# A change to a kernel

A Trainium2 kernel in raw Bass. Each change is traced through the code before it is run; then its result is given, and at the end why.

## The inputs

The reference program's inputs, by name, type and shape:

~~~text
x: float32 [8, 256, 256]
ctx_2048: float32 [8, 64, 256]
mask_Bx1xSxS2_ff0: float32 [8, 1, 256, 64]
mask_BxS2_ik0: int32 [8, 64]
L0_xattn_Wq: float32 [256, 256]
L0_xattn_bq: float32 [256]
L0_xattn_Wk: float32 [256, 64]
L0_xattn_bk: float32 [64]
L0_xattn_Wv: float32 [256, 64]
L0_xattn_bv: float32 [64]
L0_xattn_Wo: float32 [256, 256]
L0_xattn_bo: float32 [256]
L0_xattn_gamma: float32 [256]
L0_xattn_beta: float32 [256]
L1_xattn_q_w: float32 [256, 256]
L1_xattn_q_b: float32 [256]
L1_xattn_kv_w: float32 [256, 512]
L1_xattn_kv_b: float32 [512]
L1_xattn_out_w: float32 [256, 256]
L1_xattn_out_b: float32 [256]
L1_xattn_postnorm_w: float32 [256]
L1_xattn_mlp_w1: float32 [256, 1024]
L1_xattn_mlp_b1: float32 [1024]
L1_xattn_mlp_w2: float32 [1024, 256]
L1_xattn_mlp_b2: float32 [256]
L2_xattn_w_q: float32 [256, 256]
L2_xattn_w_k: float32 [256, 256]
L2_xattn_w_v: float32 [256, 256]
L2_xattn_w_o: float32 [256, 256]
L2_xattn_alpha: float32 []
L3_xattn_ln1_scale: float32 [256]
L3_xattn_ln1_offset: float32 [256]
L3_xattn_wq1: float32 [256, 2048]
L3_xattn_bq1: float32 [2048]
L3_xattn_wk1: float32 [256, 2048]
L3_xattn_bk1: float32 [2048]
L3_xattn_wv1: float32 [256, 2048]
L3_xattn_bv1: float32 [2048]
L3_xattn_wo1: float32 [2048, 256]
L3_xattn_bo1: float32 [256]
L3_xattn_bias_k1: float32 [1, 1, 16, 128]
L3_xattn_bias_v1: float32 [1, 1, 16, 128]
L3_xattn_ln2_scale: float32 [256]
L3_xattn_ln2_offset: float32 [256]
L3_xattn_wq2: float32 [256, 2048]
L3_xattn_bq2: float32 [2048]
L3_xattn_wk2: float32 [256, 2048]
L3_xattn_bk2: float32 [2048]
L3_xattn_wv2: float32 [256, 2048]
L3_xattn_bv2: float32 [2048]
L3_xattn_wo2: float32 [2048, 256]
L3_xattn_bo2: float32 [256]
L3_xattn_bias_k2: float32 [1, 1, 16, 128]
L3_xattn_bias_v2: float32 [1, 1, 16, 128]
L3_xattn_ln_mlp_scale: float32 [256]
L3_xattn_ln_mlp_offset: float32 [256]
L3_xattn_w_fc1: float32 [256, 1024]
L3_xattn_b_fc1: float32 [1024]
L3_xattn_w_fc2: float32 [1024, 256]
L3_xattn_b_fc2: float32 [256]
~~~

## The kernel

This version passes the check below. Parts that the changes do not touch are left out, as marked.

~~~python
from contextlib import ExitStack
import numpy as np
import concourse.bass as bass
from concourse import mybir
F32 = mybir.dt.float32
I32 = mybir.dt.int32
F32R = mybir.dt.float32r
BF16 = mybir.dt.bfloat16
ALU = mybir.AluOpType
ACT = mybir.ActivationFunctionType
X = mybir.AxisListType.X
PARTS = ((0, 0), (0, 1), (1, 0))
# ... lines 13 to 18 left out
P = 128
D = 256
KT = D // P
B = 8
S = 256
SC = 64
# ... lines 25 to 27 left out
C = B * SC
# ... lines 29 to 44 left out
H3, D3 = 16, 128
# ... lines 46 to 48 left out
BUNS = 3
# ... lines 50 to 59 left out
FIRST = 2 * D
WQ, WO = FIRST, FIRST + D + 2
SPLIT = WO + D
BUN = SPLIT + 4
LN_ROW = D + 1
class Steps:
    def __init__(self, sem, name, steps):
        self.sem, self.steps, self.per, self.k = sem(name), list(steps), len(steps), 0
# ... lines 68 to 80 left out
        self.sem, self.per, self.seed = sem(name), per, per + 1
# ... lines 82 to 88 left out
        self.sem, self.per, self.seed = earlier.sem, per, earlier.end(iterations)
# ... lines 90 to 94 left out
def build(nc, io, out):
    ctx = ExitStack()
    with ctx:
        def sem(name):
            return ctx.enter_context(nc.semaphore(name))
        def sb(name, shape, dt=F32, where=ctx):
            return where.enter_context(nc.sbuf_tensor(name, shape, dt))
        ps = ctx.enter_context(nc.psum_tensor("ps", [P, 8, 512], F32))
        xr = sb("xr", [P, NQ, D])
        cT = sb("cT", [P, KT, C])
# ... lines 105 to 139 left out
        qp0 = [sb(f"qp0_{n}", [P, KT, S], F32R, where=l0) for n in ("high", "low")]
        kp0 = [sb(f"kp0_{n}", [P, KT, 4 * SC], F32R, where=l0) for n in ("high", "low")]
# ... lines 142 to 174 left out
        tc1 = sb("tc1", [P, KT, C], where=l1p)
        pc1 = sb("pc1", [P, 3, KT, C], BF16, where=l1p)
# ... lines 177 to 183 left out
        def mlp_tiles(m, raw_a, raw_b, where):
            part = lambda name, shape: [sb(f"{name}{m}_{c}", shape, F32R, where=where) for c in ("high", "low")]
# ... lines 186 to 197 left out
        k2 = xT[:, 0, 0:KT * C].rearrange("p (k b n) -> p k b n", k=KT, b=B)
        v2 = sb("v2", [SC, B, D], where=mlp1)
# ... lines 200 to 204 left out
        t2 = sb("t2", [P, KT, C], where=mlp1)
# ... lines 206 to 208 left out
        late = ExitStack()
        g3 = sb("g3", [P, KT, B, KEYS3], where=late)
        v3 = sb("v3", [P, B, HP, D], where=late)
        hn = [sb(f"hn{t}", [P, D], where=late) for t in range(2)]
        st3 = sb("st3", [P, 6], where=late)
# ... lines 214 to 239 stand in the diff
        m3 = mlp_tiles(3, bun_m3[:, 0:KT * F].rearrange("p (k f) -> p k f", k=KT),
                       bun_m3[:, KT * F:].rearrange("p (f d) -> p f d", f=FT), fin)
        xc3 = sb("xc3", [P, KT, CH], where=fin)
        hnm = [sb(f"hnm{t}", [P, D], where=fin) for t in range(2)]
        stm = sb("stm", [P, 6], where=fin)
# ... lines 245 to 248 left out
        dma_bun = [sem(f"loaded_heads_{t}") for t in range(BUNS)]
# ... lines 250 to 259 left out
        A0 = tallies("l0_act", own_act, q_high=1, heads_out=4, weights=4, high=4, heads_turned=2, normed_turned=2, normalised=2)
        D0t = tallies("l0_dve", own_dve, q_low=1, masked=4, maxima=4, inverse=2, heads=2, sums=2, stats=2,
                      mean=2, eps=2, normed=2)
        G0s = tallies("l0_pool", own_pool, k_high=1, k_low=1, shifted=4, root=2, scaled=2, rows=2, bias=2)
# ... lines 264 to 269 left out
        G1 = tallies("l1_pool", own_pool, k_ctx_rest=1, k_ctx_mid=1, k_ctx_low=1, rows=2, values_zero=2, values_ones=2, q_rest=1, k_rest=1, q_mid=1, k_mid=1, q_low=1, k_low=1, values=1,
                     mask=1, bias=1, root=1)
# ... lines 272 to 282 left out
        DM[0].update(mlp_counts(G1, B, first=("k_ctx_rest", QC), rows=("k_ctx_mid", QC)))
        GM = [mlp_counts(G1, B, x_low=("q_low", 1), wb_low=("k_low", 4), root=("root", QC), xb=("bias", QC))]
        for of, steps in ((EM, dict(up=FT, down=QC, turned=QC)), (AM, dict(gelu=FT, h_high=FT, xc=QC, wa_high=4)),
                          (DM, dict(h_low=FT, wa_low=4, wb_high=4, x_high=1, stats=QC, mean=QC, eps=QC, normed=QC, first=QC, rows=QC)),
                          (GM, dict(x_low=1, wb_low=4, root=QC, xb=QC))):
            turns = lambda k: 1 if k in ("wa_high", "wa_low", "wb_high", "wb_low") else NCH
            of.append({k: LaterTally(of[0][k], turns(k) if k not in ("turned", "xc", "stats", "mean", "eps", "normed", "root") else 0, per)
# ... lines 290 to 296 left out
        DH = counting_on(D0t, out="q_low", offset="masked", centred="normed", small="maxima", bias_sum="eps", differences="mean",
                         ctx_low="stats", scaled="sums")
        DH.update(tallies("heads_dve", own_dve, keys=1, values=1))
        AH = counting_on(A0, scores="heads_turned", out="normed_turned")
        AH["rounded"], AH["own_high"] = LaterTally(A0["weights"], B, 2), LaterTally(A0["high"], B, 2)
        AH["ctx_high"] = Tally(sem, "heads_act_ctx_high", 1, own_act)
        GH = dict(first_columns=LaterTally(G0s["k_high"], B, 1), low=LaterTally(G0s["shifted"], B, 2))
        dma_ln = sem("loaded_ln_rows")
        E3 = tallies("attn_pe", own_pe, normed=2, scores=2, turned_a=2, turned_b=2, out=2)
        D3t = tallies("attn_dve", own_dve, stats=2, mean=2, eps=2, normed=2, max=2, floor=2, shifted=2, sum=2, inverse=2, rows=2)
        A3 = tallies("attn_act", own_act, normed=2, weights=2, copied_a=2, copied_b=2)
        G3 = tallies("attn_pool", own_pool, root=2, bias=2, weights=2)
        def attn_end(t, a):
            return t.end((a + 1) * B)
# ... lines 311 to 377 left out
        def _(sp):
            sp.dma_start(cT[:, :, :], io["ctxT"]).then_inc(dma_c, 16)
# ... lines 380 to 389 left out
            def wait(t, i, k=0):
                sp.wait_ge(t.sem, t.at(i, k))
                settle(sp)
# ... lines 393 to 452 left out
            sp.dma_start(so3[:, :], io["ln_rows"][0, :].partition_broadcast(P)).then_inc(dma_ln, 16)
            for m in range(2 * H3):
                if m >= BUNS:
                    wait(GH["low"], m - BUNS, 1)
                    wait(DH["bias_sum"], m - BUNS)
                sp.dma_start(bun[m % BUNS], io[f"heads{m // H3}"][m % H3, :, :]).then_inc(dma_bun[m % BUNS], 16)
                if m == H3 + BUNS - 1:
                    sp.dma_start(so3[:, :], io["ln_rows"][1, :].partition_broadcast(P)).then_inc(dma_ln, 16)
            wait(GH["low"], 2 * H3 - 1, 1)
            wait(DH["bias_sum"], 2 * H3 - 1)
# ... lines 463 to 470 left out
        def _(pe):
# ... lines 472 to 492 left out
            def wait(t, i, k=0):
                pe.wait_ge(t.sem, t.at(i, k))
# ... lines 495 to 519 left out
            def turn0(i, u):
                wait(A0["weights"], i, u)
                wait(A0["high"], i, u - 1)
# ... lines 523 to 529 left out
            def values0(i, u):
                wait(A0["high"], i, u)
# ... lines 532 to 811 left out
            def mlp_down(m, w, i, first):
# ... lines 813 to 815 left out
                for f in range(FT):
# ... lines 817 to 821 left out
                    if m == 0:
                        for move, k in step2(i, FT * (first // 2) + f):
                            move2(move, k)
                    for t in tiles:
                        high, low = (h[:, f, t * P:(t + 1) * P] for h in w["h"])
                        mm(ps[:, 2 + t, :], high, w["wb"][:, f, :, :].rearrange("p c d -> p (c d)"), start=f == 0, stop=False)
                        last = mm(ps[:, 2 + t, 0:D], low, w["wb"][:, f, 0, :], start=False, stop=f == FT - 1)
                        if f == FT - 1:
                            last.then_inc(EM[m]["down"].sem, 1)
            def mlp_products(m, w):
                for i in range(NCH):
                    for f in range(FT):
                        mlp_up(m, w, i, f)
                        if m and i == 0 and f == 1:
                            pe.wait_ge(D3t["rows"].sem, attn_end(D3t["rows"], 1))
                            pe.wait_ge(A3["copied_b"].sem, attn_end(A3["copied_b"], 1))
# ... lines 838 to 844 left out
            def head_weights(m, part):
                w = (wh3, wl3)[part][m % 2]
                return dict(wk=w[:, 0:D].rearrange("p (k n) -> p k n", k=KT), wv=w[:, D:2 * D].rearrange("p (k n) -> p k n", k=KT),
                            wqT=w[:, WQ:WQ + D], wo=w[:, WO:SPLIT])
            def head_own(m, name, bank):
                wait(AH["rounded"], m, 0)
                wait(GH["low"], m, 0)
                wait(DH[name], m - 1)
                for n, (a, b) in enumerate(PARTS):
                    for kt in range(KT):
                        last = mm(ps[:, bank, :], head_weights(m, a)["w" + name[0]][:, kt, :], cp3[b][:, kt, :],
                                  start=n == 0 and kt == 0, stop=n == len(PARTS) - 1 and kt == KT - 1)
                last.then_inc(EH[name].sem, 1)
            def head_scores(m):
                wait(AH["rounded"], m, 1)
                wait(GH["low"], m, 1)
                wait(DH["keys"], m)
                wait(AH["scores"], m - 1)
# ... lines 863 to 867 left out
            def head_out(m):
                wait(DH["values"], m)
                wait(AH["out"], m - 1)
                wait(DH["out"], m - 1)
# ... lines 872 to 876 left out
            def bias_row(a):
                wait(DH["bias_sum"], (a + 1) * H3 - 1)
                mm(ps[:, 3, 0:D], const("minus_half").broadcast_to([P, P]), vs3[:, :], start=True, stop=True).then_inc(EH["rest"].sem, 1)
            def first_normed(a, k):
                wait(D3t["normed"], a * B, k)
                for kt in range(KT):
                    last = tr(ps[:, 2 * k, kt * P:(kt + 1) * P], hn[k][:, kt * P:(kt + 1) * P], ident)
                last.then_inc(E3["normed"].sem, 1)
# ... lines 885 to 892 stand in the diff
                    if m:
                        head_scores(m)
                    if m and m + 1 < end:
                        head_own(m + 1, "keys", 2)
                    if m + 1 == end:
# ... lines 898 to 904 left out
            wait(AH["ctx_high"], 0)
            wait(DH["ctx_low"], 0)
# ... lines 907 to 916 left out
            def attend(a):
                def wait(t, i, k):
                    pe.wait_ge(t.sem, t.at(i, k + a * B * t.per))
                def turn_normed(i, k, first=False):
                    wait(D3t["normed"], i, k)
                    wait(A3["normed"], i, k - 1)
                    if first:
                        for t in (DH["out"], AH["out"]):
                            pe.wait_ge(t.sem, t.end((a + 1) * H3))
# ... lines 926 to 932 left out
                def scores(i, k):
                    t, b = k % 2, i + k // 2
                    wait(A3["normed"], i, k)
                    wait(D3t["shifted"], i, k - 2)
                    for c in range(2):
                        for kt in range(KT):
                            last = mm(ps[:, 2 * t + c, :], hT[t][:, kt, :], g3[:, kt, bass.ds(b, 1), c * 512:(c + 1) * 512],
                                      start=kt == 0, stop=kt == KT - 1)
                    last.then_inc(E3["scores"].sem, 1)
                def turn(i, k):
                    t = k % 2
                    wait(G3["weights"], i, k)
# ... lines 945 to 951 left out
                def rows_out(i, k, half):
                    o = ps[:, 7, 0:D]
                    wait(A3["copied_" + "ab"[half]], i, k)
                    if half == 0:
                        wait(D3t["rows"], i, k - 1)
# ... lines 957 to 975 left out
                pe.wait_ge(D2["rows"].sem, D2["rows"].end(NQ))
                scores(0, 0)
                turn_normed(0, 2, first=True)
                pe.wait_ge(DH["small"].sem, DH["small"].end(a + 1))
# ... lines 980 to 984 left out
            for a in range(2):
                if a:
                    pe.wait_ge(D3t["rows"].sem, attn_end(D3t["rows"], 0))
                    pe.wait_ge(A3["copied_b"].sem, attn_end(A3["copied_b"], 0))
                heads_of(a)
                pe.wait_ge(AH["scores"].sem, AH["scores"].end((a + 1) * H3))
                attend(a)
            pe.wait_ge(D3t["shifted"].sem, attn_end(D3t["shifted"], 1))
            mlp_products(1, m3)
        @block.scalar
        def _(act):
# ... lines 996 to 1001 left out
            def wait(t, i, k=0):
                act.wait_ge(t.sem, t.at(i, k))
# ... lines 1004 to 1034 left out
            def turned0(i, u):
# ... lines 1036 to 1039 left out
                last.then_inc(A0["high"].sem, 1)
# ... lines 1041 to 1044 left out
            def normed0(i, c):
                wait(D0t["normed"], i, c)
                wait(E0["normed_turned"], i, c - 2)
                wait(G0s["scaled"], i, c - 2)
# ... lines 1049 to 1178 left out
            def mlp_gelu(m, w, loaded, func):
# ... lines 1180 to 1183 left out
                for i in range(NCH):
                    for f in range(FT):
                        wait(EM[m]["up"], i, f)
                        wait(DM[m]["h_low"], i, f - 2)
                        nc.scalar.activation(w["hf"][f % 2][:, :], ps[:, f % 2, :], func, bias=fvec(m, f)
# ... lines 1189 to 1194 left out
                    for h in range(0 if m else STEPS2):
                        for move, k in step2(i, h):
                            move2(move, k)
                        if i == 1 and h == 8:
                            context_high(0)
                        elif i == 2 and h in (4, 8, 12):
                            rounded(*((0, 0), (0, 1), (1, 0))[h // 4 - 1])
            def rounded(m, part):
                act.wait_ge(dma_bun[m % BUNS], 16 * (m // BUNS + 1))
                wait(EH["values" if part == 0 else "out"], m - 2)
                if part:
                    wait(DH["centred"], m)
                cols = slice(0, FIRST) if part == 0 else slice(FIRST, SPLIT)
                copy(wh3[m % 2][:, cols], bun[m % BUNS][:, cols]).then_inc(AH["rounded"].sem, 1)
            def own_high(m, name, bank, column, o):
                wait(EH[name], m)
                wait(DH["differences"], m)
                copy(o[:, :], ps[:, bank, :], bias=db3[m % 2][:, column:column + 1]).then_inc(AH["own_high"].sem, 1)
            def head_scores(m):
                h = m % H3
# ... lines 1215 to 1217 left out
                last.then_inc(AH["scores"].sem, 1)
            def head_out(m):
                h, t = m % H3, m % 2
                wait(EH["out"], m)
                copy(v3[HALF * t:HALF * (t + 1), 0:B:2, h // 2, :], ps[0:HALF, 6:8, :].rearrange("p k (c n) -> p (k c) n", c=2)
                     ).then_inc(AH["out"].sem, 1)
            def context_high(a):
                copy(cp3[0][:, :, :], cT[:, :, :]).then_inc(AH["ctx_high"].sem, 1)
# ... lines 1226 to 1228 left out
            for h in range(TAIL2):
# ... lines 1230 to 1235 left out
                elif h == 5:
                    rounded(1, 1)
            def first_normed(a, k):
                wait(E3["normed"], a * B, k)
                copy(hT[k][:, :, :], ps[:, 2 * k, 0:D].rearrange("p (k n) -> p k n", k=KT)).then_inc(A3["normed"].sem, 1)
# ... lines 1241 to 1249 stand in the diff
                for m in range(first, end):
                    if m and m + 1 < end:
                        rounded(m + 1, 1)
                    head_scores(m)
                    if m + 1 < end:
                        own_high(m + 1, "keys", 2, 0, kh[0])
                    if m + 2 < end:
                        rounded(m + 2, 0)
# ... lines 1258 to 1264 left out
            def attend(a):
                def wait(t, i, k):
                    act.wait_ge(t.sem, t.at(i, k + a * B * t.per))
                def normed(i, k):
                    wait(E3["normed"], i, k)
                    wait(E3["scores"], i, k - 2)
                    copy(hT[k % 2][:, :, :], ps[:, 6, 0:D].rearrange("p (k n) -> p k n", k=KT)).then_inc(A3["normed"].sem, 1)
                def weights(i, k):
                    wait(D3t["shifted"], i, k)
                    exp(p3[k % 2][:, :, :], p3[k % 2][:, :, :], scale=SCALE3).then_inc(A3["weights"].sem, 1)
                def copied(i, k):
                    wait(E3["out"], i, k - 1)
                    for half, name in ((0, "a"), (1, "b")):
                        wait(E3[f"turned_{name}"], i, k)
                        copy(pT3[half][:, :, :], ps[:, 4 + half, :].rearrange("p (k n) -> p k n", k=4)
                             ).then_inc(A3[f"copied_{name}"].sem, 1)
                def batch(i, left=NQ, first=False):
                    for k in range(2):
                        copied(i, k)
                        if first and k == 0:
                            weights(0, 1)
                        if k + 3 < left:
                            normed(i, k + 3)
                        for move, t in feed(a, i, k):
                            if move == "T":
# ... lines 1290 to 1295 stand in the diff
                                act.wait_ge(E3["scores"].sem, E3["scores"].at(B + 3, 1))
                                mlp_weights(1, m3, n)
                normed(0, 2)
                weights(0, 0)
                batch(0, first=True)
                for i in range(1, B - 2):
                    batch(i)
                batch(B - 2, left=4)
                batch(B - 1, left=2)
# ... lines 1305 to 1311 stand in the diff
                attend(a)
            mlp_gelu(1, m3, dma_m3, ACT.Gelu)
        @block.vector
        def _(dve):
            v = nc.vector
# ... lines 1317 to 1326 left out
            for mt in range(KT):
                for j in range(4):
                    last = v.tensor_scalar(kbd[:, mt, :, j * SC:(j + 1) * SC], ps[:, mt, :].rearrange("p (b k) -> p b k", b=B),
                                           pvec("L0_bk", mt), const("quarter", j), ALU.add, ALU.mult)
            last.then_inc(pdv.sem, pdv.did("k0"))
            def values0():
                dve.wait_ge(ppe.sem, ppe.now(0, "v0"))
                dve.wait_ge(ppo.sem, ppo.now(0, "zeros"))
                for hf in range(2):
                    v.tensor_scalar(vbd[:, :, hf, 0:D0], ps[:, 6, :].rearrange("p (g d) -> p g d", d=D0),
                                    const("half", hf), None, ALU.mult)
                    last = v.tensor_scalar(vbd[:, :, hf, D0:D0 + 1], ones[:, 0:B * G0].unsqueeze(2), const("half", hf), None, ALU.mult)
                last.then_inc(pdv.sem, pdv.did("v0"))
            def mask_row0():
                v.tensor_scalar(mask1[:, :], maski[:, :], 0.0, MASKED, ALU.is_equal, ALU.mult).then_inc(pdv.sem, pdv.did("m1"))
            def values_ctx1():
                dve.wait_ge(ppe.sem, ppe.now(0, "v1"))
                for e in range(2):
                    heads = vc1[:, :, :, :].rearrange("p b (g e r) d -> p (b g) e r d", e=2, r=2)[:, :, e]
                    v.tensor_scalar(heads[:, :, :, D1:D1 + 1],
                                    const("half", e).unsqueeze(2).unsqueeze(3).broadcast_to([P, B * H1 // 4, 2, 1]),
                                    1.0, None, ALU.mult)
                    last = v.tensor_scalar(heads[:, :, :, 0:D1],
                                           ps[:, 0:4, :].rearrange("p k (g e r d) -> p (k g) e r d", e=2, r=2, d=D1)[:, :, e],
                                           const("half", e), None, ALU.mult)
                last.then_inc(pdv.sem, pdv.did("v1"))
            def wait(t, i, k=0):
                dve.wait_ge(t.sem, t.at(i, k))
# ... lines 1355 to 1357 left out
            def queries0(i):
                wait(A0["q_high"], i)
                for mt in range(KT):
                    last = v.scalar_tensor_tensor(qp0[1][:, mt, :], ps[:, 7, mt * S:(mt + 1) * S], pvec("L0_bq", mt),
                                                  qp0[0][:, mt, :].bitcast(F32), ALU.add, ALU.subtract)
                last.then_inc(D0t["q_low"].sem, 1)
            def maxima0(i, u):
# ... lines 1365 to 1368 left out
                own(D0t["masked"], i, u, v.tensor_tensor(
                    p, ps[:, 2 * hf:2 * hf + 2, :].rearrange("p j (h k) -> p (j h) k", k=SC),
                    mask0[:, bass.ds(2 * i + t, 1), :].broadcast_to([P, H0 // 2, SC]), ALU.add))
                v.tensor_reduce(mx0[u][:, :], p, X, ALU.max).then_inc(D0t["maxima"].sem, 1)
            def sums0(i, c):
                wait(E0["projected"], i, c)
                wait(G0s["bias"], i, c)
# ... lines 1376 to 1380 left out
                v.tensor_scalar(mv0[c][:, 2:3], mv0[c][:, 1:2], EPS0, None, ALU.add).then_inc(D0t["eps"].sem, 1)
# ... lines 1382 to 1420 left out
            def heads_out1(i, t):
# ... lines 1422 to 1426 left out
                v.tensor_tensor(ao1[:, t, :].rearrange("p (h d) -> p h d", h=H1), av[:, :, 0:D1],
                                ri1[:, t, :].unsqueeze(2).broadcast_to([P, H1, D1]), ALU.mult).then_inc(D1t["heads"].sem, 1)
            def residual1(i):
                wait(E1["projected"], i)
                wait(G1["bias"], i)
# ... lines 1432 to 1436 left out
                v.tensor_scalar(ms1[:, 1, :], ms1[:, 0, :], 1.0 / D, EPS1, ALU.mult, ALU.add).then_inc(D1t["mean"].sem, 1)
# ... lines 1438 to 1444 left out
            def maxima_low1(i):
                wait(A1["max_high"], i)
                v.tensor_tensor(mp1[:, 1, :], ps[0:QT_B * H1, 7, 0:P], mp1[:, 0, :], ALU.subtract).then_inc(D1t["max_low"].sem, 1)
# ... lines 1448 to 1464 left out
            def mlp_normed(i, t):
# ... lines 1466 to 1470 left out
                v.tensor_scalar(mv[:, 2:3], mv[:, 1:2], EPS3, None, ALU.add).then_inc(DM[1]["eps"].sem, 1)
                wait(GM[1]["root"], i, t)
                wait(EM[1]["turned"], i, t - 2)
                v.tensor_scalar(hnm[t % 2][:, :], rows, mv[:, 0:1], mv[:, 3:4], ALU.subtract, ALU.mult
# ... lines 1475 to 1481 left out
            def move2(move, k):
                sm = sm2[k % 2]
                if move == "m":
# ... lines 1485 to 1488 left out
                    v.tensor_scalar(sm[:, 0:1], sm[:, 3:4], SCALE2, None, ALU.mult).then_inc(D2["shift"].sem, 1)
                elif move == "s":
                    wait(A2["weights"], k)
                    own(D2["sum"], k, 0, v.tensor_reduce(sm[:, 1:2], p2[k % 2][:, :], X, ALU.add))
                    v.reciprocal(sm[:, 2:3], sm[:, 1:2]).then_inc(D2["inverse"].sem, 1)
                elif move == "y":
                    wait(E2["out"], k)
                    wait(D2["inverse"], k)
                    v.scalar_tensor_tensor(xr[:, k, :], ps[:, 1, 0:D], sm[:, 2:3], xr[:, k, :], ALU.mult, ALU.add).then_inc(D2["rows"].sem, 1)
            def mlp_up_low(m, w, n):
                cols = slice(n * F // 4, (n + 1) * F // 4)
                wait(AM[m]["wa_high"], 0, n)
                v.tensor_tensor(w["wa"][1][:, :, cols], w["raw_a"][:, :, cols], w["wa"][0][:, :, cols].bitcast(F32), ALU.subtract
# ... lines 1502 to 1505 left out
            def mlp_rows(m, w, loaded):
# ... lines 1507 to 1513 left out
                for i in range(NCH):
                    for f in range(FT):
                        wait(AM[m]["h_high"], i, f)
                        v.tensor_tensor(w["h"][1][:, f, :], w["hf"][f % 2][:, :], w["h"][0][:, f, :].bitcast(F32), ALU.subtract
# ... lines 1518 to 1522 left out
                    for t in range(QC):
                        for h in range(0 if m or t % 2 else STEPS2 // 2):
                            for move, k in step2(i, STEPS2 // 2 * (t // 2) + h):
                                move2(move, k)
                            if i == 1 and t and h == 2:
# ... lines 1528 to 1533 stand in the diff
                        own(DM[m]["first"], i, t, v.tensor_tensor(rows, ps[:, 2 + t, 0:D], w["xb"][t % 2][:, :], ALU.add))
                        v.tensor_tensor(rows, ps[:, 2 + t, D:2 * D], rows, ALU.add).then_inc(DM[m]["rows"].sem, 1)
            def own_low(m, name, k, bank, parts):
                wait(AH["own_high"], m, k)
                v.scalar_tensor_tensor(parts[1][:, :], ps[:, bank, :], db3[m % 2][:, k:k + 1], parts[0][:, :].bitcast(F32),
                                       ALU.add, ALU.subtract).then_inc(DH[name].sem, 1)
            def head_columns(m):
                w = bun[m % BUNS]
                dve.wait_ge(dma_bun[m % BUNS], 16 * (m // BUNS + 1))
                wait(AH["own_high"], m - 2, 1)
                wait(DH["values"], m - 2)
                v.tensor_tensor(db3[m % 2][:, :], w[:, SPLIT:SPLIT + 2], w[:, SPLIT + 2:SPLIT + 4], ALU.subtract
                                ).then_inc(DH["differences"].sem, 1)
                wait(DH["offset"], m - 1)
# ... lines 1548 to 1564 stand in the diff
                v.tensor_tensor(cp3[1][:, :, :], cT[:, :, :], cp3[0][:, :, :].bitcast(F32), ALU.subtract).then_inc(DH["ctx_low"].sem, 1)
            mlp_rows(0, m1, dma_m1)
            for h in range(TAIL2):
                for move, k in step2(NCH, h):
                    move2(move, k)
                if h == 2:
                    own_low(0, "keys", 0, 2, kh)
                elif h == 4:
                    own_low(0, "values", 1, 3, vh)
            def head_out(m):
                h, t = m % H3, m % 2
                wait(EH["out"], m)
                v.tensor_copy(v3[HALF * t:HALF * (t + 1), 1:B:2, h // 2, :],
                              ps[HALF:P, 6:8, :].rearrange("p k (c n) -> p (k c) n", c=2)).then_inc(DH["out"].sem, 1)
# ... lines 1579 to 1587 stand in the diff
                    if m + 2 < end:
                        head_columns(m + 2)
                    if m + 1 < end:
                        own_low(m + 1, "keys", 0, 2, kh)
                    head_out(m)
# ... lines 1593 to 1596 left out
                v.scalar_tensor_tensor(vs3[:, :], ps[:, 3, 0:D], -2.0, prow(f"bo{a + 1}"), ALU.mult, ALU.add
                                       ).then_inc(DH["small"].sem, 1)
            def attend(a):
                def wait(t, i, k):
                    dve.wait_ge(t.sem, t.at(i, k + a * B * t.per))
                def own3(name, i, k, ins):
                    ins.then_inc(D3t[name].sem, 1)
                    wait(D3t[name], i, k)
                def rows(i, k):
                    return xr[:, bass.ds(2 * i + k, 1), :].rearrange("p o n -> p (o n)")
                def stats(i, k):
# ... lines 1608 to 1612 left out
                    v.tensor_scalar(mv[:, 2:3], mv[:, 1:2], EPS3, None, ALU.add).then_inc(D3t["eps"].sem, 1)
                def normed(i, k):
                    mv = mv3[k % 2]
                    wait(G3["root"], i, k)
                    wait(E3["normed"], i, k - 2)
                    v.tensor_scalar(hn[k % 2][:, 1:D], rows(i, k)[:, 1:D], mv[:, 0:1], mv[:, 3:4], ALU.subtract, ALU.mult
                                    ).then_inc(D3t["normed"].sem, 1)
                def shifted(i, k):
# ... lines 1621 to 1624 left out
                    wait(G3["weights"], i, k - 2)
                    own3("floor", i, k, v.tensor_scalar(p3[t][:, :, SC], mx3[t][:, :], 0.0, None, ALU.min))
                    v.tensor_tensor(p3[t][:, :, 0:SC], sc, p3[t][:, :, SC:SC + 1].broadcast_to([P, H3, SC]), ALU.add
                                    ).then_inc(D3t["shifted"].sem, 1)
                def inverse(i, k):
                    t = k % 2
                    wait(A3["weights"], i, k)
                    wait(G3["weights"], i, k - 2)
                    own3("sum", i, k, v.tensor_reduce(sm3[t][:, :], p3[t][:, :, :], X, ALU.add))
                    v.reciprocal(sm3[t][:, :], sm3[t][:, :]).then_inc(D3t["inverse"].sem, 1)
# ... lines 1635 to 1641 stand in the diff
                            stats(i, k + 4)
                        if k + 2 < left:
                            shifted(i, k + 2)
                        if k + 4 < left:
                            normed(i, k + 4)
# ... lines 1647 to 1652 stand in the diff
                            elif move == "a":
                                mlp_up_low(1, m3, t)
                            elif move == "X":
                                mlp_input_high(1, m3, 0)
                            elif move == "C":
# ... lines 1658 to 1671 left out
                for t in (EH["out"], AH["scores"], AH["out"]):
                    dve.wait_ge(t.sem, t.end((a + 1) * H3))
# ... lines 1674 to 1680 left out
                inverse(0, 1)
                for i in range(B - 2):
                    batch(i)
                batch(B - 2, left=4)
                batch(B - 1, left=2)
# ... lines 1686 to 1691 stand in the diff
            mlp_rows(1, m3, dma_m3)
        @block.gpsimd
        def _(pool):
            g = nc.gpsimd
            for s in [ppo]:
# ... lines 1697 to 1703 left out
            def xq(i, t):
                return xr[:, bass.ds(2 * i + t, 1), :].rearrange("p o n -> p (o n)")
            def wait(t, i, k=0):
                pool.wait_ge(t.sem, t.at(i, k))
# ... lines 1708 to 1711 left out
            def parts1(i, kind):
                x, parts = t1[kind][:, :, :], pt1[kind][i % 2]
                wait(A1[f"{kind}_high"], i)
                alone1(G1[f"{kind}_rest"], i, 0, g.tensor_tensor(x, x, parts[:, 0, :, :], ALU.subtract))
                alone1(G1[f"{kind}_mid"], i, 0, g.tensor_copy(parts[:, 1, :, :], x))
                g.tensor_tensor(parts[:, 2, :, :], x, parts[:, 1, :, :], ALU.subtract).then_inc(G1[f"{kind}_low"].sem, 1)
            def keys0(i):
# ... lines 1719 to 1724 left out
                g.tensor_tensor(kp0[1][:, :, :], k, kp0[0][:, :, :].bitcast(F32), ALU.subtract).then_inc(G0s["k_low"].sem, 1)
            def shift0(i, u):
                wait(D0t["maxima"], i, u)
                p = p0[u][:, :].rearrange("p (h k) -> p h k", k=SC)
                g.tensor_tensor(p, p, mx0[u][:, :].unsqueeze(2).broadcast_to([P, H0 // 2, SC]), ALU.subtract).then_inc(G0s["shifted"].sem, 1)
            def keys_ctx1():
                wait(A1["k_ctx_high"], 0)
                g.tensor_tensor(tc1[:, :, :], tc1[:, :, :], pc1[:, 0, :, :], ALU.subtract).then_inc(G1["k_ctx_rest"].sem, 1)
# ... lines 1733 to 1737 left out
                g.tensor_tensor(pc1[:, 2, :, :], tc1[:, :, :], pc1[:, 1, :, :], ALU.subtract).then_inc(G1["k_ctx_low"].sem, 1)
            def rows0(i, c):
                wait(A0["normalised"], i, c)
                wait(G0s["rows"], i, c - 1)
                g.tensor_tensor(xg0[:, :], xn0[c][:, :], prow("L0_gamma"), ALU.mult).then_inc(G0s["scaled"].sem, 1)
                wait(G0s["scaled"], i, c)
                settle(pool)
                g.tensor_tensor(xq(i, c), xg0[:, :], prow("L0_beta"), ALU.add).then_inc(G0s["rows"].sem, 1)
            def bias0(i, c):
                wait(D0t["sums"], i, c - 2)
                settle(pool)
                g.tensor_tensor(xb0[c][:, :], xq(i, c), prow("L0_bo"), ALU.add).then_inc(G0s["bias"].sem, 1)
# ... lines 1750 to 1796 left out
            def bias1(i):
                if i:
                    wait(D1t["sums"], i - 1)
                g.tensor_tensor(xb1[:, :, :], xr[:, QT_B * i:QT_B * (i + 1), :], prow("L1_bo").unsqueeze(1).broadcast_to([P, QT_B, D]),
                                ALU.add).then_inc(G1["bias"].sem, 1)
# ... lines 1802 to 1827 left out
            def mlp_input_low(m, w, i):
                wait(DM[m]["x_high"], i)
                high, low = w["x"][i % 2]
                x = xc3[:, :, :] if m else nT[:, :, i * CH:(i + 1) * CH]
                g.tensor_tensor(low[:, :, :], x, high[:, :, :].bitcast(F32), ALU.subtract).then_inc(GM[m]["x_low"].sem, 1)
            def mlp_down_low(m, w, n):
                f = slice(2 * n, 2 * n + 2)
                wait(DM[m]["wb_high"], 0, n)
                g.tensor_tensor(w["wb"][:, f, 1, :], w["raw_b"][:, f, :], w["wb"][:, f, 0, :].bitcast(F32), ALU.subtract
                                ).then_inc(GM[m]["wb_low"].sem, 1)
            def low(m, part):
                wait(AH["rounded"], m, part)
                cols = slice(0, FIRST) if part == 0 else slice(FIRST, SPLIT)
                g.tensor_tensor(wl3[m % 2][:, cols], bun[m % BUNS][:, cols], wh3[m % 2][:, cols].bitcast(F32), ALU.subtract
                                ).then_inc(GH["low"].sem, 1)
            def mlp_low(m, w, bias):
# ... lines 1844 to 1847 left out
                for i in range(NCH):
                    for t in range(QC):
                        if t == 2:
# ... lines 1851 to 1855 left out
                            elif m == 0:
                                for part in ((0, 0), (0, 1), (1, 0)):
                                    low(*part)
                        wait(DM[m]["rows"], i, t - 2)
                        g.tensor_tensor(w["xb"][t % 2][:, :], xr[:, i * QC + t, :], prow(bias), ALU.add).then_inc(GM[m]["xb"].sem, 1)
# ... lines 1861 to 1869 left out
            def attend(a):
                def wait(t, i, k):
                    pool.wait_ge(t.sem, t.at(i, k + a * B * t.per))
                def root3(i, k):
                    wait(D3t["eps"], i, k)
                    root(mv3[k % 2][:, 3:4], mv3[k % 2][:, 2:3]).then_inc(G3["root"].sem, 1)
                def weights(i, k):
                    t = k % 2
                    wait(D3t["inverse"], i, k)
                    wait(E3["turned_b"], i, k - 2)
                    g.tensor_tensor(pn3[t][:, :, :], p3[t][:, :, 0:SC], sm3[t][:, :].unsqueeze(2).broadcast_to([P, H3, SC]), ALU.mult
                                    ).then_inc(G3["weights"].sem, 1)
# ... lines 1882 to 1888 stand in the diff
                        if k + 4 < left:
# ... lines 1890 to 1895 stand in the diff
                            elif move == "x":
                                mlp_input_low(1, m3, 0)
                            elif move == "c":
# ... lines 1899 to 1906 stand in the diff
                        low(m + 1, 1)
                    if m == 0:
                        first_columns()
                    if m + 2 < end:
                        low(m + 2, 0)
# ... lines 1912 to 1915 left out
                for t in (DH["out"], EH["out"], AH["out"], AH["scores"]):
                    pool.wait_ge(t.sem, t.end(end))
                pool.wait_ge(DH["small"].sem, DH["small"].end(a + 1))
# ... lines 1919 to 1925 left out
            for a in range(2):
                if a:
                    pool.wait_ge(E3["out"].sem, attn_end(E3["out"], 0))
                    pool.wait_ge(D3t["rows"].sem, attn_end(D3t["rows"], 0))
                attend(a)
            pool.wait_ge(E3["out"].sem, attn_end(E3["out"], 1))
            pool.wait_ge(D3t["rows"].sem, attn_end(D3t["rows"], 1))
            mlp_low(1, m3, "b_fc2")
def kernel(**inputs):
# ... lines 1935 to 1944 left out
    rows = np.arange(P)
    const = np.concatenate([
        np.eye(P, dtype=f), (rows[:, None] // D0 % 4 == np.arange(4)).astype(f) * f(SCALE0),
# ... lines 1948 to 1960 left out
    def heads(n):
        g = lambda name: a[f"L3_xattn_{name}{n}"]
        out = np.zeros((H3, P, BUN), f)
        for h in range(H3):
# ... lines 1965 to 1967 left out
            out[h, :, WQ + 1:WQ + 1 + D] = last_first(g("wq")[:, c].T)
            out[h, :, WQ + 1 + D] = g("bq")[c]
# ... lines 1970 to 1998 left out
~~~

## The check

Each version is built for the chip and then run in the instruction-level simulator with its race detector on. The run must end, and the outputs must be finite and agree with the reference within bounds. A version can fail by a data race, a semaphore race, a deadlock, NaN or inf, wrong values, a read of memory that it has not written, or a refusal by the build. The simulator fills memory that was never written with NaN and refuses most reads of bytes that still belong to an earlier tile. The race detector takes semaphore waits and drains, with what follows from them, as order. Queue order serves between TensorE's matmuls and transposes, except in the row-tile case below; on another engine it does not order a compute instruction's write after an earlier compute instruction's read, whatever the distance. It also counts as data races, when nothing orders them, two engines on one PSUM bank and 32-partition quadrant, reads included; two matmuls from different row tiles of one tiling mode into one bank and quadrant; and two Pool instructions in which different Q7 cores both read or both write the same 16 partitions, the cores being counted from each operand's start partition. A wait on an engine's compute instruction covers its earlier compute instructions. Most reads of SBUF or PSUM bytes last written under another tensor's name are refused, padding included.

## Change 1, to the kernel above

~~~diff
--- before.py
+++ after.py
@@ -214,26 +214,28 @@
         mv3 = [sb(f"mv3_{t}", [P, 4], where=late) for t in range(2)]
         mx3 = [sb(f"mx3_{t}", [P, H3], where=late) for t in range(2)]
         sm3 = [sb(f"sm3_{t}", [P, H3], where=late) for t in range(2)]
-        hT = [sb(f"hT_{t}", [P, KT, P], where=late) for t in range(2)]
+        hT = [cT[:, t, 0:KT * P].rearrange("p (k n) -> p k n", k=KT) for t in range(2)]
+        xb3 = [cT[:, t, KT * P:KT * P + D] for t in range(2)]
+        db3 = [sb(f"db3_{t}", [P, 2], where=late) for t in range(2)]
+        pT3 = [sb("pT3_0", [P, 4, P], where=late)]
         sb("beside_l2", [P, 64], where=late)
         bun_m3 = sb("bun_m3", [P, KT * F + FT * D], where=late)
-        so3 = sb("so3", [P, 2 * LN_ROW], where=late)
-        vs3 = sb("vs3", [P, D], where=late)
         bun = [bun_m3[:, t * BUN:(t + 1) * BUN] for t in range(BUNS)]
         uv3 = bun_m3[:, BUNS * BUN:BUNS * BUN + LN_ROW]
+        so3 = bun_m3[:, BUNS * BUN + LN_ROW:BUNS * BUN + 3 * LN_ROW]
+        vs3 = sb("vs3", [P, D], where=late)
+        cp3 = [sb(f"cp3_{n}", [P, KT, C], F32R, where=late) for n in ("high", "low")]
+        wh3, wl3 = ([sb(f"w{n}3_0", [P, SPLIT], F32R, where=late)] for n in "hl")
         prep = ExitStack()
-        cp3 = [sb(f"cp3_{n}", [P, KT, C], F32R, where=prep) for n in ("high", "low")]
-        wh3 = [sb(f"wh3_{t}", [P, SPLIT], F32R, where=prep) for t in range(2)]
-        wl3 = [sb(f"wl3_{t}", [P, SPLIT], F32R, where=prep) for t in range(2)]
+        wh3.append(sb("wh3_1", [P, SPLIT], F32R, where=prep))
+        wl3.append(sb("wl3_1", [P, SPLIT], F32R, where=prep))
         kh = [sb(f"kh_{n}", [P, C], F32R, where=prep) for n in ("high", "low")]
         vh = [sb(f"vh_{n}", [P, C], F32R, where=prep) for n in ("high", "low")]
-        db3 = [sb(f"db3_{t}", [P, 2], where=prep) for t in range(2)]
         prep.close()
         at3 = ExitStack()
         p3 = [sb(f"p3_{t}", [P, H3, SC + 1], where=at3) for t in range(2)]
         pn3 = [sb(f"pn3_{t}", [P, H3, SC], where=at3) for t in range(2)]
-        pT3 = [sb(f"pT3_{t}", [P, 4, P], where=at3) for t in range(2)]
-        xb3 = [sb(f"xb3_{t}", [P, D], where=at3) for t in range(2)]
+        pT3.append(sb("pT3_1", [P, 4, P], where=at3))
         at3.close()
         late.close()
         fin = ExitStack()
@@ -885,8 +887,6 @@
             def heads_of(a):
                 first, end = a * H3, (a + 1) * H3
                 if a:
-                    wait(AH["ctx_high"], a)
-                    wait(DH["ctx_low"], a)
                     head_own(first, "keys", 2)
                     head_own(first, "values", 3)
                 for m in range(first, end):
@@ -1241,9 +1241,6 @@
             def heads_of(a):
                 first, end = a * H3, (a + 1) * H3
                 if a:
-                    context_high(a)
-                    rounded(first, 0)
-                    rounded(first, 1)
                     rounded(first + 1, 0)
                     own_high(first, "keys", 2, 0, kh[0])
                     own_high(first, "values", 3, 1, vh[0])
@@ -1290,6 +1287,8 @@
                                 mlp_columns(0, t, bank=6)
                         if k + 2 < left:
                             weights(i, k + 2)
+                        if a == 0 and i == B - 2:
+                            rounded(H3, k)
                         for move, n in feed(a, i, k):
                             if move == "A":
                                 act.wait_ge(dma_m3, 32)
@@ -1305,7 +1304,6 @@
             for a in range(2):
                 if a:
                     act.wait_ge(E3["out"].sem, attn_end(E3["out"], 0))
-                    act.wait_ge(D3t["rows"].sem, attn_end(D3t["rows"], 0))
                 heads_of(a)
                 for t in (EH["out"], DH["out"]):
                     act.wait_ge(t.sem, t.end((a + 1) * H3))
@@ -1528,6 +1526,8 @@
                                 context_low(0)
                             elif i == 2 and h == 2:
                                 head_columns(t // 2)
+                                if t == 0:
+                                    head_bias(0)
                         rows = xr[:, i * QC + t, :]
                         wait(EM[m]["down"], i, t)
                         wait(GM[m]["xb"], i, t)
@@ -1548,17 +1548,21 @@
                 v.tensor_tensor_reduce(uv3[:, :], w[:, WQ + 1:WQ + 1 + LN_ROW], so3[:, LN_ROW:2 * LN_ROW], 1.0, 0.0,
                                        ALU.mult, ALU.add, w[:, WQ:WQ + 1]).then_inc(DH["offset"].sem, 1)
                 if m % H3:
+                    head_bias(m)
+                wait(DH["offset"], m)
+                v.tensor_tensor(w[:, WQ + 1:WQ + 1 + D], w[:, WQ + 1:WQ + 1 + D], so3[:, 0:D], ALU.mult).then_inc(DH["scaled"].sem, 1)
+                wait(DH["scaled"], m)
+                v.tensor_scalar(w[:, WQ + 1:WQ + D], w[:, WQ + 1:WQ + D], w[:, WQ + D:WQ + D + 1], None, ALU.subtract
+                                ).then_inc(DH["centred"].sem, 1)
+            def head_bias(m):
+                w = bun[m % BUNS]
+                if m % H3:
                     wait(DH["bias_sum"], m - 1)
                     v.scalar_tensor_tensor(vs3[:, :], w[:, WO:SPLIT], w[:, SPLIT + 3:SPLIT + 4], vs3[:, :], ALU.mult, ALU.add
                                            ).then_inc(DH["bias_sum"].sem, 1)
                 else:
                     v.tensor_scalar(vs3[:, :], w[:, WO:SPLIT], w[:, SPLIT + 3:SPLIT + 4], None, ALU.mult
                                     ).then_inc(DH["bias_sum"].sem, 1)
-                wait(DH["offset"], m)
-                v.tensor_tensor(w[:, WQ + 1:WQ + 1 + D], w[:, WQ + 1:WQ + 1 + D], so3[:, 0:D], ALU.mult).then_inc(DH["scaled"].sem, 1)
-                wait(DH["scaled"], m)
-                v.tensor_scalar(w[:, WQ + 1:WQ + D], w[:, WQ + 1:WQ + D], w[:, WQ + D:WQ + D + 1], None, ALU.subtract
-                                ).then_inc(DH["centred"].sem, 1)
             def context_low(a):
                 dve.wait_ge(dma_ln, 16 * (a + 1))
                 wait(AH["ctx_high"], a)
@@ -1579,9 +1583,8 @@
             def heads_of(a, early):
                 first, end = a * H3, (a + 1) * H3
                 if a:
-                    context_low(a)
-                    head_columns(first)
                     own_low(first, "keys", 0, 2, kh)
+                    head_bias(first)
                     head_columns(first + 1)
                     own_low(first, "values", 1, 3, vh)
                 for m in range(first, end):
@@ -1635,7 +1638,7 @@
                 def residual(i, k):
                     wait(E3["out"], i, k)
                     wait(G3["bias"], i, k)
-                    v.tensor_tensor(rows(i, k), ps[:, 7, 0:D], xb3[k % 2][:, :], ALU.add).then_inc(D3t["rows"].sem, 1)
+                    v.tensor_tensor(rows(i, k), ps[:, 7, 0:D], xb3[k % 2], ALU.add).then_inc(D3t["rows"].sem, 1)
                 def batch(i, left=NQ):
                     for k in range(2):
                         if k + 4 < left:
@@ -1647,6 +1650,9 @@
                         if k + 2 < left:
                             inverse(i, k + 2)
                         residual(i, k)
+                        if a == 0 and (i, k) == (B - 3, 1):
+                            dve.wait_ge(dma_ln, 32)
+                            head_columns(H3)
                         for move, t in feed(a, i, k):
                             if move == "N":
                                 mlp_normed(0, t)
@@ -1686,6 +1692,7 @@
             for a in range(2):
                 if a == 1:
                     dve.wait_ge(E3["out"].sem, attn_end(E3["out"], 0))
+                    dve.wait_ge(G3["bias"].sem, attn_end(G3["bias"], 0))
                     dve.wait_ge(A3["copied_b"].sem, attn_end(A3["copied_b"], 0))
                 attend(a)
             dve.wait_ge(E3["out"].sem, attn_end(E3["out"], 1))
@@ -1882,7 +1889,7 @@
                 def bias(i, k):
                     wait(D3t["rows"], i, k - 2)
                     settle(pool)
-                    g.tensor_tensor(xb3[k % 2][:, :], xq(i, k), vs3[:, :], ALU.add).then_inc(G3["bias"].sem, 1)
+                    g.tensor_tensor(xb3[k % 2], xq(i, k), vs3[:, :], ALU.add).then_inc(G3["bias"].sem, 1)
                 def batch(i, left=NQ):
                     for k in range(2):
                         bias(i, k)
@@ -1890,6 +1897,8 @@
                             root3(i, k + 4)
                         if k + 2 < left:
                             weights(i, k + 2)
+                        if a == 0 and (i, k) in ((B - 2, 1), (B - 1, 0)):
+                            low(H3, 1 - k)
                         for move, t in feed(a, i, k):
                             if move == "N":
                                 mlp_root(0, t)
@@ -1899,8 +1908,6 @@
                                 mlp_down_low(1, m3, t)
                 first, end = a * H3, (a + 1) * H3
                 if a:
-                    low(first, 0)
-                    low(first, 1)
                     low(first + 1, 0)
                 for m in range(first, end):
                     if m + 1 < end:
~~~

### Trace

1. Hunks in order.
 - Buffers: `hT[t]` becomes `cT[:, t, 0:256]`, `xb3[t]` becomes `cT[:, t, 256:512]`. `db3`, `pT3_0`, `cp3`, `wh3_0`, `wl3_0` move to `late`. `so3` moves into `bun_m3`. `wh3_1` and `wl3_1` stay in `prep`, and `pT3_1` stays in `at3`.
 - PE `heads_of(1)`: the waits on `ctx_high` and `ctx_low` go.
 - Scalar `heads_of(1)`: `context_high`, `rounded(16, 0)` and `rounded(16, 1)` go.
 - Scalar `batch`: `rounded(H3, k)` is added for a=0, i=6.
 - Scalar outer loop: the wait on `D3t["rows"]` goes.
 - Vector `mlp_rows`: `head_bias(0)` is added. `head_columns` is split, with a new `head_bias`.
 - Vector `heads_of(1)`: `context_low(1)` and `head_columns(16)` go, `head_bias(16)` comes.
 - Vector `residual` takes `xb3[k % 2]`. `head_columns(16)` runs after `residual(5, 1)`. A `G3["bias"]` wait is added.
 - Pool `bias` takes `xb3[k % 2]`. `low(16, 0)` runs at (6, 1) and `low(16, 1)` at (7, 0). Both leave the start of the second round.

2. Shapes. `cT` is [128, 2, 512] fp32. `hT[0]` covers plane 0, columns 0..255, viewed as [128, 2, 128], and `xb3[0]` covers columns 256..511. Plane 1 holds the other pair, so nothing overlaps. `hT[t][:, kt, :]` is a 128-column fp32 operand as before. `xb3[k % 2]` is a plain [128, 256] view, legal for Pool and Vector since it is SBUF. Names agree too, because both write and read go through `cT`.

3. Is `cT` dead when `hT` is first written? The scalar copy in `first_normed(0, k)` waits for `E3["normed"]`, which PE issues after `wait(D3t["normed"], a * B, k)`. Vector ran `context_low(0)` inside `mlp_rows(0, ...)`, earlier on its queue, and a wait on it covers that read. `context_low` itself waits for `AH["ctx_high"]`, so the scalar read of `cT` is ordered as well. Pool writes `xb3` only after `for t in (DH["out"], EH["out"], AH["out"], AH["scores"])`, which covers Vector, Scalar and PE.

4. Does the second round need `cT`? Its only printed uses there were `context_high(1)` and `context_low(1)`, both removed. `cp3` now sits in `late`, outside the region shared with `at3`, so `head_own(16, ...)` reads the parts from the first round. The context is the same for both rounds. The PE waits that went concerned a rewrite that no longer exists.

5. Space. One `wh3` tile is SPLIT = 1026 words, 4104 bytes. Old `prep`: 8192 (`cp3`) + 16416 + 8192 (`kh`, `vh`) + 16 = 32816. New `late` gains 8192 + 8208 + 2048 + 16 and loses 2048 (`hT`) + 2056 (`so3`), net +14360. The new `prep` is 8208 + 8192 = 16400, and the new `at3` is 8320 + 8192 + 2048 = 18560. The new peak relative to old `late` is 14360 + 18560 = 32920, so growth is 104 bytes before padding. The full total cannot be formed from the printed lines.

6. `so3` in `bun_m3`: `uv3` ends at word 3090 + 257 = 3347, and `so3` takes 3347..3860. F is left out; the bundle holds KT * F + FT * D words, 4096 if F is 1024. The final load of `bun_m3` follows `wait(GH["low"], 2 * H3 - 1, 1)`. `low(31, 1)` follows `rounded(31, 1)`, which waits for `DH["centred"]`, after the last `so3` read. The reload with `ln_rows[1]` comes at m = 18, after `low(15, 1)`, so first-round reads are over.

7. `db3` now lies before `beside_l2`, at `hT`'s old address. `head_columns(0)` writes `db3[0]` at i = 2 of `mlp_rows(0, m1, ...)`, while layer 2's moves still run. Before, nothing printed before `beside_l2` was written that early. Could these 16 bytes fall on a live `mlp1` tile such as `p2` or `sm2`? The tail of `mlp1` is `v2`, lines 200 to 204, which are left out along with the `mlp_tiles` sizes, and `t2` (4096 bytes). If `t2` lies there, it is plausibly dead by chunk 2; if a softmax tile lies there, it is a race. The printed lines do not settle it. This risk stays open.

8. Vector in the first round: `head_columns(0)`, then `head_bias(0)` takes the `else` branch and starts `vs3`. At t = 2, `head_columns(1)` calls `head_bias(1)`, which waits for `bias_sum` of 0. The increments keep the order 0, 1, 2.

9. Vector at (5, 1): `dve.wait_ge(dma_ln, 32)`. The SP queue reaches that DMA after `low(15, 1)` and `bias_sum` 15, both finished before attention 0. `head_columns(16)` waits for bundle 16 in slot 1, value 16 * 6 = 96; SP needs `low(13, 1)` and `bias_sum` 13 for it. `own_high(14, 1)` and `values` 14 have passed, so `db3[0]` is free. It leaves `vs3` alone because 16 % 16 = 0, and Pool's `bias` is still reading `vs3`.

10. Scalar at i = 6: k = 0 gives `rounded(16, 0)` into `wh3_0`, which is in `late` and no longer under `p3`. k = 1 gives part 1 and waits for `centred` 16. Vector issues that after `residual(5, 1)`, which needs no scalar work later than the scalar's batch 5, so there is no cycle. Pool then runs `low(16, 0)` at (6, 1) and `low(16, 1)` at (7, 0). `1 - k` gives parts 0 and 1 in that order, matching `at(m, part)`.

11. `vs3` in round two: `head_bias(16)` writes it after `G3["bias"]` reaches the end of attention 0, so Pool's reads are done. `head_columns(17)` then adds head 17 after `bias_sum` 16. SP's reuse of slot 1 for bundle 19 waits for `bias_sum` 16 and `low(16, 1)`, which covers the late read of columns WO..SPLIT.

12. The scalar loses its `rows` wait. `rounded(17, 0)` writes `wh3_1`, prep bytes 0..4103, over `p3_0`. Pool's `weights` and Vector's `inverse` read `p3`; PE's `turn` waits for `G3["weights"]`, and the scalar still waits for `E3["out"]`. `kh` and `vh` (8208..16399) fall on `p3_1` and `pn3`, covered likewise. `xb3`, the one tile Vector's `residual` read there, has moved to `cT`. The PSUM rewrite of banks 2 and 3 is behind PE's own `rows` wait.

13. Start of round two: scalar `own_high(16, keys)` needs PE `head_own(16)`, which needs `rounded(16, 0)` and `low(16, 0)`, both issued in attention 0. Vector `own_low(16)` follows. Pool goes to `low(17, 0)`, which needs only `rounded(17, 0)`. The chain closes without a loop.

14. Back to `at3` in attention 1: `p3` now overlays `wh3_1`, `wl3_1` and the head of `kh`. Vector waits for `EH["out"]` at the end of head 31 first, and PE's last reads of those tiles precede that increment. Tiles in `fin` start from the same base as `late`, and `g3` and `v3` have not shifted.

15. Weighing: ordering and counts close for every printed access. The riskiest new access with a closing line is Pool's and the scalar's writing of `cT`, closed by `wait(D3t["normed"], a * B, k)` and Pool's `DH["out"]` wait. Left open are the early `db3` write below `beside_l2`, which would be a data race, and about 100 bytes of growth. The forecast is a pass.

Verdict before the run: it passes the check (chance of passing: 69 in 100).

### Result

The version read memory that it had not written, or went out of bounds.

~~~text
RuntimeError: Attempt to read data for sbuf tensor v2 (id: 106) accessed memory that's potentially conflicting with
  - db3_0 (line 101, 
~~~

## Trying a fix

Step 7 found this: the message, cut after `db3_0 (line 101,`, names `v2`, the layer 2 tile of `mlp1`, as read where `db3_0` was written. `db3` must lie past `bun_m3`, among addresses already used early; that also restores the start of `bun_m3`.

~~~diff
--- before.py
+++ after.py
@@ -217,5 +217,4 @@
         hT = [cT[:, t, 0:KT * P].rearrange("p (k n) -> p k n", k=KT) for t in range(2)]
         xb3 = [cT[:, t, KT * P:KT * P + D] for t in range(2)]
-        db3 = [sb(f"db3_{t}", [P, 2], where=late) for t in range(2)]
         pT3 = [sb("pT3_0", [P, 4, P], where=late)]
         sb("beside_l2", [P, 64], where=late)
@@ -225,4 +224,5 @@
         so3 = bun_m3[:, BUNS * BUN + LN_ROW:BUNS * BUN + 3 * LN_ROW]
         vs3 = sb("vs3", [P, D], where=late)
+        db3 = [sb(f"db3_{t}", [P, 2], where=late) for t in range(2)]
         cp3 = [sb(f"cp3_{n}", [P, KT, C], F32R, where=late) for n in ("high", "low")]
         wh3, wl3 = ([sb(f"w{n}3_0", [P, SPLIT], F32R, where=late)] for n in "hl")
~~~

`pT3_0` takes 2048 bytes, exactly what both `hT` tiles took, and is written only in attention, so `bun_m3` regains its old start. `db3` then lies where `so3` and `vs3` used to lie, clear of `v2`. It stays outside `prep`, so the early `head_columns(16)` remains safe. The space total is unchanged, the size of that tail having built already. The remaining risk is a later fault in the second round that this stop hid. Chance of passing: 82 in 100.

The patched version passed the check.

The run confirms that placing `db3` after `vs3` removes the overlap; the patched version was not run on a chip. The patch cures the fault, adds no wait and gives up no part of the change. "where `so3` and `vs3` used to lie" is off: counted from the end of `bun_m3`, `db3` takes bytes 1024 to 1039 before padding, inside old `so3` alone. That this place is clear of `v2` rests on the run, since the lines that fix the address of `v2` and those that read it are left out. A place after `wl3_0` would likely serve too.

## Why change 1 failed

The rule that decides the case comes from the check: most reads of bytes last written under another tensor's name are refused. It takes no account of whether the early writer's own waits are complete.

Before the change, `hT` held this place and was first written in `first_normed`, while `db3` stood in `prep`, beyond the spacer.

An overlap there would very likely put `db3` numbers among the values on a chip too (not run).

The trace in hindsight. Step 7 reached the right write and left it undecided: "The printed lines do not settle it". Step 15 then forecast a pass over that open risk. Step 7 listed `v2` in the tail of `mlp1`, yet weighed only `t2`, `p2` and `sm2` as victims and took `t2` as "plausibly dead by chunk 2". It never asked how long `v2` lives.

The printed code gave a strong hint. The spacer is called `beside_l2`, and in the passing kernel every printed `late` or `prep` tile that the head preparation fills during layer 2 (`bun_m3`, `so3`, `vs3`, `cp3`, `wh3`, `wl3`, `kh`, `vh`, `db3`) is declared after it. `db3` was the one such tile that the change moved in front. Vector's loop `for h in range(TAIL2)` shows layer 2 moves still running after `mlp_rows`.

The class was off as well: step 7 and step 15 called the risk a data race, while the check reports it as a bad read. The byte count of step 5 (14360 and 104) recounts correctly, but growth at the end says nothing about this overlap.

To carry over. When a change moves a tile within stacked SBUF regions, compare its first write with the last read of every tile that shares those addresses from an earlier region. A tile written early that crosses a spacer such as `beside_l2` is a likely fault, and that overlap must be weighed before a pass is forecast.
